# A change to a kernel

A Trainium2 kernel in raw Bass. Each change is traced through the code before it is run; then its result is given, and at the end why.

## The inputs

From the reference program:

~~~python
kernel_name = 'mk_vit_tower_cls_d1_tok_img768_r4_59e121'
~~~

The reference program's inputs, by name, type and shape:

~~~text
x: float32 [4, 3, 512, 192]
cls_tok: float32 [1, 1, 192]
L0_tok_freq_bands: float32 [6]
L0_tok_W: float32 [192, 6912]
L0_attn_norm1_w: float32 [192]
L0_attn_norm2_w: float32 [192]
L0_attn_wq: float32 [192, 512]
L0_attn_wk: float32 [192, 512]
L0_attn_wv: float32 [192, 192]
L0_attn_wo: float32 [192, 192]
L0_attn_bo: float32 [192]
L0_attn_u_param: float32 [8, 64]
L0_attn_v_param: float32 [8, 64]
L0_attn_w_pos: float32 [8, 64, 32]
L0_attn_w1: float32 [192, 384]
L0_attn_b1: float32 [384]
L0_attn_w2: float32 [384, 192]
L0_attn_b2: float32 [192]
L0_ffn_W1_w: float32 [192, 576]
L0_ffn_W1_b: float32 [576]
L0_ffn_W2_w: float32 [192, 192]
L0_ffn_W2_b: float32 [192]
L0_ffn_r_w: float32 [192, 8]
L0_ffn_r_b: float32 [8]
L0_ffn_fc_w: float32 [8, 192, 768]
L0_ffn_fc_b: float32 [8, 768]
L0_ffn_proj_w: float32 [8, 768, 192]
L0_ffn_proj_b: float32 [8, 192]
L0_ffn_ln1_w: float32 [192]
L0_ffn_ln1_b: float32 [192]
L0_ffn_ln2_w: float32 [192]
L0_ffn_ln2_b: float32 [192]
~~~

## The kernel

This version passes the check below. Parts that the changes do not touch are left out, as marked.

~~~python
from contextlib import ExitStack
import math
import numpy as np
import concourse.bass as bass
from concourse import mybir
ALU = mybir.AluOpType
ACT = mybir.ActivationFunctionType
AX = mybir.AxisListType
F32 = mybir.dt.float32
F32R = mybir.dt.float32r
BF16 = mybir.dt.bfloat16
U32 = mybir.dt.uint32
I32 = mybir.dt.int32
B = 4
N = 512
L = N + 1
D = 192
DC = D // 2
BANDS = 6
# ... lines 20 to 25 stand in the diff
TILES = [(t * TILE, min(TILE, L - t * TILE)) for t in range(5)]
NT = len(TILES)
WROWS = 112
H1, DK1, DV1, NPOS = 8, 64, 24, 32
REACH = 256
CHUNK, CHUNKS = 171, 3
POSW = (CHUNK - 1) * (CHUNKS - 1) + CHUNK
H2, DH2 = 12, 16
G4 = 4
VW = 32
FF1 = 2 * D
EXPERTS, TOPK, HID = 8, 2, 4 * D
HC = HID // 128
NO_SIGN = 0x7FFFFFFF
TWO_PI = 6.283185307179586
EPS = 1e-5
BIG = 1e30
GROUPS = [(c0, 2, f) for c0 in (0, 2) for f in range(BANDS)] + [(4, 1, j) for j in range(BANDS // 2)]
UNITS = [(c0 + i, f) for c0, n, f in GROUPS for i in range(n)]
NE = len(GROUPS)
NU = len(UNITS)
BLOCKS = ((0, 128), (128, 64))
# ... lines 48 to 51 left out
def embed_phase(nc, s):
    NF = 3
    sem = s.sem
# ... lines 55 to 57 left out
    consts_set, edges_set = sem("consts_set"), sem("edges_set")
    rounded, turn_done, aturn_done = sem("rounded"), sem("turn_done"), sem("aturn_done")
    sin_done, cos_done, feat_free, passed = sem("sin_done"), sem("cos_done"), sem("feat_free"), sem("turns_passed")
    w_hi, w_lo, hi_done, lo_done = sem("w_hi"), sem("w_lo"), sem("hi_done"), sem("feat_lo")
    pairs = [g for g in range(NE) if GROUPS[g][1] == 2]
    NPAIR = len(pairs)
    sums_done, tokens_done, stated, aggregated = sem("sums_done"), sem("tokens_done"), sem("stated"), sem("aggregated")
    rooted, inverted, y_ready, h1_ready = sem("rooted"), sem("inverted"), sem("y_ready"), sem("h1_ready")
    h1_flipped, h1_out, kept = sem("h1_flipped"), sem("h1_out"), sem("kept")
    cls_stated, cls_rooted, cls_rows, cls_flipped, cls_cols_set, cls_set = (
# ... lines 68 to 80 stand in the diff
        near = sb("near", [128, NF, 2, N], I32)
# ... lines 82 to 85 left out
        stats, mean_var = sb("stats", [128, 4, 6]), sb("mean_var", [128, 4, 2])
# ... lines 87 to 101 stand in the diff
        block = ctx.enter_context(nc.Block(no_gpsimd_drain=True))
# ... lines 103 to 108 stand in the diff
                    if g == max(0, GROUPS.index((c - c % 2, 2 if c < 4 else 1, 0)) - 3):
# ... lines 110 to 112 left out
                if g in pairs:
                    sp.dma_start(raw[:, g], s.d["tok_wT"][k0 + 2:k0 + 4].rearrange("k p n -> p k n")).then_inc(raw_in[g], 16)
                if g == 1:
                    sp.dma_start(s.ident[:, :], s.d["ident"]).then_inc(ident_in, 16)
                    sp.dma_start(norm1[:, :], s.d["norm1_cols"]).then_inc(cls_in, 16)
                    sp.dma_start(cls_row[:, 0, :], s.d["cls_row"]).then_inc(cls_in, 16)
                    sp.dma_start(b2_rows[:, :], s.d["m_b2_rows"]).then_inc(rows_in, 16)
# ... lines 120 to 125 stand in the diff
                    sp.dma_start(x[:, c, :], s.d["xT"][b, c]).then_inc(x_in[c], 16)
                    if b >= 2 and c == 1:
# ... lines 128 to 156 stand in the diff
                pool.wait_ge(tokens_done, b * 4 + 4)
                pool.wait_ge(kept, b * 16 + 16)
                pool.tensor_tensor(base[:, :, :], tokens[:, :, :], b2_rows[:, :].unsqueeze(1).broadcast_to([128, 4, D]), ALU.add).then_inc(base_set, 1)
        @block.vector
        def _(dve):
# ... lines 162 to 164 left out
            def whole(b, g, first):
                c0, n, f = GROUPS[g]
# ... lines 167 to 175 left out
            def reduce(b, g, first):
                c0, n, f = GROUPS[g]
# ... lines 178 to 212 left out
            def take_last_sums():
# ... lines 214 to 216 left out
                for m in range(4):
# ... lines 218 to 220 left out
                    dve.tensor_tensor(tokens[:, m, :], tokens[:, m, :], sums[m][:, D:2 * D], ALU.add).then_inc(tokens_done, 1)
# ... lines 222 to 225 left out
            def normalize_last():
# ... lines 227 to 230 left out
                dve.wait_ge(h1_flipped, i * 2 + 2)
# ... lines 232 to 239 stand in the diff
            def normalize(i):
# ... lines 241 to 244 left out
                for m in range(4):
                    dve.tensor_scalar(s.y[:, bass.ds(i, 1), m, :].rearrange("p b n -> p (b n)"), tokens[:, m, :], mean_var[:, m, 0:1], inv[:, 0, m:m + 1],
                                      ALU.subtract, ALU.mult).then_inc(y_ready, 1)
                dve.wait_ge(h1_flipped, i * 2 + 2)
# ... lines 249 to 254 stand in the diff
                dve.wait_ge(cls_stated, 1)
                dve.bn_aggr(cls_mean_var[:, :], cls_stats[:, :]).then_inc(cls_stated, 1)
            def cls_norm():
# ... lines 258 to 260 left out
                for k, row in enumerate((s.y_cls[:, :], cls_row[:, 1, :])):
                    dve.tensor_scalar(row, cls_row[:, 0, :], cls_mean_var[:, 0:1], cls_inv[:, k:k + 1],
# ... lines 263 to 268 stand in the diff
                        cls_norm()
                    reduce(b, g, first)
                    if g + 2 < NE:
                        whole(b, g + 2, first)
                    elif more:
                        whole(b + 1, g + 2 - NE, False)
                    absolute(b, g)
                    if g - 1 in pairs:
                        rest(b, g - 1)
                    if first and g in pairs:
                        split_weights(g)
                    if not first and g == 1:
# ... lines 281 to 302 stand in the diff
                n, r = GROUPS[g][1], g % NF
                act.wait_ge(turn_done, b * NE + g + 1)
                if g >= NF or not first:
                    act.wait_ge(feat_free, b * NE + g - NF + 1)
                act.activation(feat[:, r, 0, 0:n, :], turn[:, r, 0:n, :], ACT.Sin, scale=TWO_PI).then_inc(sin_done, 1)
                act.wait_ge(aturn_done, b * NE + g + 1)
                act.activation(feat[:, r, 1, 0:n, :], aturn[:, r, 0:n, :], ACT.Sin,
                               bias=half_pi[:, :], scale=-TWO_PI).then_inc(cos_done, 1)
            def split_weights(g):
                act.wait_ge(raw_in[g], 16)
                act.copy(w_parts[:, g, :, 0, :], raw[:, g]).then_inc(w_hi, 1)
            def first_parts(b, g):
# ... lines 315 to 317 left out
                act.copy(parts[:, r, 0], feat[:, r, :, 1, :]).then_inc(hi_done, 1)
            def take_roots(i):
                act.wait_ge(aggregated, i * 4 + 4)
                for k in range(2):
                    root = act.activation(roots[:, k, :], mean_var[:, :, 1], ACT.Sqrt, bias=eps[:, k:k + 1],
# ... lines 323 to 335 stand in the diff
                    for k in range(2):
                        root = act.activation(cls_roots[:, k:k + 1], cls_mean_var[:, 1:2], ACT.Sqrt, bias=eps[0:1, k:k + 1], scale=1.0 + EPS * k)
                    root.then_inc(cls_rooted, 1)
                group(0, g, True)
# ... lines 340 to 346 stand in the diff
                        first_parts(b, g)
                    if g == 3:
# ... lines 349 to 355 stand in the diff
            pe.sem_inc(h1_flipped, 2)
            def group(b, g, first):
# ... lines 358 to 395 left out
                else:
                    pe.wait_ge(sums_done, b * 4 + 4)
# ... lines 398 to 407 stand in the diff
            def last_groups(b):
# ... lines 409 to 417 left out
            def image(b, first, last=False):
                for g in range(NE - NF if last else NE):
                    group(b, g, first)
                    if not first and g == 6:
                        turn_h1(b - 1)
# ... lines 423 to 443 stand in the diff
    NG = H1 * NT
# ... lines 445 to 447 left out
    RT, MR, TT = 4, 5, LATE + 1
# ... lines 449 to 458 left out
    sem = lambda n: s.sem(f"a_{n}")
    (table_set, image_in, made, hi_done, prod_free, repeated_h, repeated_l, part1, rest1, part2, part3, stacked) = (
        sem("table_set"), sem("image_in"), sem("made"), sem("hi_done"),
        sem("prod_free"), sem("repeated_h"), sem("repeated_l"), sem("part1"), sem("rest1"), sem("part2"), sem("part3"),
        [sem(f"stacked{i}") for i in range(2)])
# ... lines 464 to 468 left out
    (total_inv, weighed, values_done, values_out, wo_done, image_done, pad_set) = (
        sem("total_inv"), sem("weighed"), sem("values_done"), sem("values_out"), sem("wo_done"), sem("image_done"),
        sem("pad_set"))
    PRODS = [("p", 0), ("p", 1), ("q", 0), ("k", 0), ("v", (0, 1)), ("v", (2, 3)), ("v", (4,))] + [
# ... lines 473 to 481 left out
    NP = len(PRODS)
    first_parts = lambda n: sum({"v": 0, "p": 1}.get(kind, 2) for kind, _ in PRODS[:n])
    NHI = first_parts(NP)
# ... lines 485 to 492 stand in the diff
        parts = sb("parts", [128, 2, 3, PADL], BF16)
        rest = sb("rest", [128, PADL])
        qpos = sb("qpos", [3 * NPOS, H1, PADL], BF16)
        pos = sb("pos", [TILE, RT, PADL])
        bias = sb("bias", [TILE, MR, PADL])
# ... lines 498 to 501 left out
        pairs = [(s.bank[2 * i], s.bank[2 * i + 1]) for i in range(4)]
        psum2 = lambda i, rows=128: s.psum[0:rows, 2 * i:2 * i + 2, 0:HALF]
        halves = lambda ap: ap.rearrange("p (w n) -> p w n", w=2)
# ... lines 505 to 513 left out
        def _(sp):
            def stack(i, hg):
                sp.wait_ge(part3, i * 2 + hg + 1)
                for j in range(G4):
                    for part in range(3):
                        sp.dma_start(qpos[NPOS * part:NPOS * part + NPOS, hg * G4 + j, :],
# ... lines 520 to 525 stand in the diff
                        if g >= RING:
                            sp.wait_ge(bias_in[(g - RING) % MR], 16 * (b * (NG // MR) + (g - RING) // MR + 1))
                            stand_alone(sp, passed)
                        if by_vector(g):
                            sp.wait_ge(pos_out_d, b * vector_parts(NG) + vector_parts(g + 1))
                        else:
                            sp.wait_ge(pos_out_a, b * scalar_parts(NG) + scalar_parts(g + 1))
                        sp.dma_start(s.shear[x, 0:r, L - 1 - REACH:L - 1 - REACH + L],
                                     pos[0:r, g % RT, 0:L]).then_inc(stored[x], 16)
                    if g >= LAG:
                        h = g - LAG
                        i0, r = TILES[h % NT]
                        x = h % RING
                        sp.wait_ge(stored[x], 16 * (b * (NG // RING) + h // RING + 1))
                        stand_alone(sp, passed)
                        if h >= MR:
                            sp.wait_ge(biased, b * NG + (h - MR) + 1)
                        row = s.shear.rearrange("x r c -> x (r c)")[x, L - 1 - i0:L - 1 - i0 + r * (s.PITCH - 1)]
                        sp.dma_start(bias[0:r, h % MR, 0:L],
                                     row.rearrange("(r c) -> r c", r=r)[:, 0:L]).then_inc(bias_in[h % MR], 16)
                if more:
                    stack(b + 1, 0)
                    stack(b + 1, 1)
                sp.wait_ge(biased, (b + 1) * NG)
                stand_alone(sp, passed)
# ... lines 551 to 556 left out
        def _(pool):
            pool.memset(bias[:, :, L:PADL], -BIG).then_inc(pad_set, 1)
            pool.memset(scores[:, :, PADL:NT * TILE], 0.0).then_inc(pad_set, 1)
# ... lines 560 to 565 stand in the diff
                stand_alone(pool, passed)
                pool.tensor_tensor(parts[:, p, 2, :], rest[:, :], parts[:, p, 1, :], ALU.subtract).then_inc(part3, 1)
            def image(b, more):
                for g in range(NG):
                    pool.wait_ge(total_inv, b * NG + g + 1)
                    stand_alone(pool, passed)
                    row = scores[0:TILES[g % NT][1], g % TT, 0:PADL]
                    pool.tensor_scalar(row, row, inv[0:TILES[g % NT][1], g % TT:g % TT + 1], 1.0, ALU.mult,
                                       ALU.mult).then_inc(weighed, 1)
                    if more and EARLY_TILES.get(g - 2) in (0, 1):
                        third_part(b + 1, EARLY_TILES[g - 2])
            third_part(0, 0)
            third_part(0, 1)
            with pool.Fori(0, B - 1) as b:
                image(b, True)
            image(B - 1, False)
        @block.tensor
# ... lines 583 to 602 stand in the diff
            def image(b, more):
# ... lines 604 to 611 left out
                def position(g):
                    h, t = divmod(g, NT)
                    i0, r = TILES[t]
# ... lines 615 to 652 left out
                def values(hg, w, jb, tiles):
# ... lines 654 to 661 left out
                    rows = TILES[jb][1]
# ... lines 663 to 669 left out
                def project(w):
                    pe.wait_ge(values_out, b * 4 + 2 + w + 1)
                    for j in range(2):
                        i0 = 1 + 128 * (2 * w + j)
                        for hg in range(2):
                            mm = pe.matmul(pairs[0][w][:, D * j:D * j + D], on[:, hg, i0:i0 + 128], wo[:, hg, :], start=hg == 0, stop=hg == 1)
                    mm.then_inc(wo_done, 1)
# ... lines 677 to 683 stand in the diff
                        pe.wait_ge(image_done, b * 2 + 2)
                    else:
                        pe.wait_ge(prod_free, b * NP + last_late(n, late_pair(n)) + 1)
# ... lines 687 to 690 left out
                def early_product(n, w):
# ... lines 692 to 697 stand in the diff
                    product(b + 1, n, early_pair(n, False), windows=(w,))
                for n in range(EARLY, NP):
# ... lines 700 to 732 left out
        def _(act):
            def take(i, n, pair, heads=(0, 1)):
                kind, p = PRODS[n]
                whole = psum2(pair)
                if kind == "v":
                    return
                act.wait_ge(made, i * NP + n + 1)
# ... lines 740 to 750 stand in the diff
                    for e in range(2):
                        h = 2 * p + e
                        act.wait_ge(hi_done, i * NHI + first_parts(n) + e + 1)
                        act.copy(kh[DK1:128, h, 0:PADL], kh[0:DK1, h, 0:PADL].bitcast(F32)).then_inc(repeated_h, 1)
            def second_part(i, p):
                act.wait_ge(rest1, i * 2 + p + 1)
                act.copy(parts[:, p, 1, :], rest[:, :]).then_inc(part2, 1)
            def image(b, more):
# ... lines 759 to 764 left out
                def put(g):
                    i0, r = TILES[g % NT]
# ... lines 767 to 769 left out
                    src = s.psum[0:TILE, 6, 0:3 * TILE].rearrange("p (j n) -> p j n", j=3)[:, :, 0:r]
# ... lines 771 to 815 left out
# ... lines 816 to 822 stand in the diff
                    second_part(0, PRODS[n][1])
                repeat(0, n)
            with act.Fori(0, B - 1) as b:
# ... lines 826 to 828 left out
            act.activation(s.idle[:, :], s.ident[:, 0:1], ACT.Sqrt)
# ... lines 830 to 838 stand in the diff
                dve.wait_ge(made, i * NP + n + 1)
# ... lines 840 to 846 stand in the diff
                    if p:
# ... lines 848 to 854 stand in the diff
                    for e in range(2):
                        h = 2 * p + e
# ... lines 857 to 864 stand in the diff
                        out.then_inc(prod_free, 1)
                        return
                    dve.wait_ge(s.lo_done, i * H1 + 2 * p + 2)
                    dve.sem_inc(prod_free, 1)
            def repeat(i, n):
                kind, p = PRODS[n]
                if kind == "k":
                    dve.wait_ge(s.lo_done, i * H1 + 2 * p + 2)
                    for e in range(2):
                        h = 2 * p + e
                        dve.tensor_copy(kl[DK1:128, h, 0:PADL], kl[0:DK1, h, 0:PADL].bitcast(F32)).then_inc(repeated_l, 1)
            def image(b, more):
# ... lines 877 to 882 left out
                def add_bias(g):
                    i0, r = TILES[g % NT]
# ... lines 885 to 912 left out
                for g in range(NG):
# ... lines 914 to 921 left out
                    if g >= 1:
# ... lines 923 to 930 stand in the diff
                if more:
# ... lines 932 to 934 left out
                for w in range(2):
                    dve.wait_ge(wo_done, b * 2 + w + 1)
# ... lines 937 to 943 stand in the diff
            with dve.Fori(0, B - 1) as b:
                image(b, True)
            image(B - 1, False)
def token_statistics(dve, s, b, c, stated, aggregated):
    n = BLOCKS[c][1]
    for half in range(2):
        dve.bn_stats(s.stats[0:n, c, half, :], s.yT[0:n, c, b, HALF * half:HALF * half + HALF - half]).then_inc(stated, 1)
    dve.wait_ge(stated, 4 * b + 2 * c + 2)
    dve.bn_aggr(s.mean_var[0:n, c, b, :], s.stats[0:n, c, :, :].rearrange("p a n -> p (a n)")).then_inc(aggregated, 1)
class GlobalNorm:
    def __init__(self, nc, s, ctx, tag, weight, bias):
        sem = lambda n: s.sem(f"{tag}_{n}")
        sb = lambda n, sh: ctx.enter_context(nc.sbuf_tensor(f"{tag}_{n}", sh, F32))
        self.s, self.weight, self.bias = s, weight, bias
# ... lines 958 to 963 left out
        self.scale, self.shift = sb("scale", [128, 2]), sb("shift", [128, 2])
# ... lines 965 to 967 left out
        for c, (_, n) in enumerate(BLOCKS):
# ... lines 969 to 971 left out
        for c, (_, n) in enumerate(BLOCKS):
# ... lines 973 to 999 left out
def tail_phase(nc, s):
    sem = lambda n: s.sem(f"t_{n}")
# ... lines 1002 to 1022 left out
    MC, DA = FF1 // 128, D + 1
# ... lines 1024 to 1027 left out
        sb = lambda n, sh, dt=F32: ctx.enter_context(nc.sbuf_tensor(f"t_{n}", sh, dt))
# ... lines 1029 to 1034 left out
        whole, hidden = sb("whole", [128, 2, MC, N // 2]), sb("hidden", [128, 2, 2, MC, N // 2], F32R)
# ... lines 1036 to 1044 left out
        rows, last_row = sb("rows", [128, B, 4, D]), sb("last_row", [1, B, D])
# ... lines 1046 to 1058 left out
        bank = s.bank
# ... lines 1060 to 1674 left out
def experts_phase(nc, s):
    sem = lambda n: s.sem(f"e_{n}")
# ... lines 1677 to 1689 left out
    GB = 3
    WIDE = HALF + 1
    PASSES, ITEMS = B * TOPK, B * TOPK * HC
    HALVES = (slice(0, HID // 2), slice(HID // 2, HID))
# ... lines 1694 to 1696 left out
        first, rest = signals
# ... lines 1698 to 1701 left out
        sb = lambda n, sh, dt=F32: ctx.enter_context(nc.sbuf_tensor(f"e_{n}", sh, dt))
        norm = GlobalNorm(nc, s, ctx, "g1", s.ln1_w, s.ln1_b)
        ones = sb("ones", [1, 128])
        mean = sb("mean", [128, 2, B])
        score, top = sb("score", [1, B, EXPERTS]), sb("top", [1, B, 8])
        index = sb("index", [1, B * 8], U32)
# ... lines 1708 to 1714 left out
        whole = sb("whole", [128, GB, PADL])
        hidden = sb("hidden", [128, 2, HC, PADL + 2], F32R)
        psum2 = lambda pair: s.psum[:, pair[0]:pair[0] + 2, 0:HALF]
        halves = lambda ap: ap.rearrange("p (w n) -> p w n", w=2)
# ... lines 1719 to 2014 left out
def output_phase(nc, s):
    sem = lambda n: s.sem(f"o_{n}")
# ... lines 2017 to 2019 left out
    with ExitStack() as ctx:
# ... lines 2021 to 2045 left out
        def _(pe):
            norm.tensor(pe)
            for n, (b, w) in enumerate(where):
# ... lines 2049 to 2052 left out
                for i in range(2):
                    i0 = 1 + 256 * w + 128 * i
# ... lines 2055 to 2061 left out
        def _(act):
            norm.scalar(act)
            act.wait_ge(norm.shifted, 1)
            for b in range(B):
                act.activation(s.yT[:, 0, b, :], s.yT[:, 0, b, :], ACT.Identity, bias=norm.shift[:, 0:1],
                               scale=norm.scale[:, 0:1]).then_inc(normed_a, 1)
            store(act, range(1, 2 * B, 2))
        @block.sync
        def _(sp):
            store(sp, range(0, 2 * B, 2))
# ... lines 2072 to 2085 stand in the diff
        s.d, s.out = d, d["out"]
        sb = lambda n, sh, dt=F32: ctx.enter_context(nc.sbuf_tensor(n, sh, dt))
# ... lines 2088 to 2095 left out
        s.sem = semaphore
        s.psum = ctx.enter_context(nc.psum_tensor("psum", [128, 8, 512], F32))
        s.bank = [s.psum[:, i, :] for i in range(8)]
        s.ident = sb("ident", [128, 128])
        s.RING, s.PITCH = 20, 2 * L
        s.shear = nc.dram_tensor("shear", [s.RING, TILE + 1, s.PITCH], F32).ap()
# ... lines 2102 to 2115 stand in the diff
        s.yT = sb("yT", [128, 2, B, PADL])
# ... lines 2117 to 2124 left out
def position_table():
# ... lines 2126 to 2131 left out
    whole = np.concatenate([near, near * np.sign(d)])
# ... lines 2133 to 2138 left out
def layouts(i):
# ... lines 2140 to 2159 left out
    a["tok_wT"] = wT.reshape(2 * NU, 128, D)
# ... lines 2161 to 2183 stand in the diff
    wo[0, 0, DV1] = np.asarray(i["L0_attn_bo"])
    a["a_wo"] = wo.reshape(2, 128, D).transpose(1, 0, 2)
# ... lines 2186 to 2197 left out
    w2[:, :, :D] = np.asarray(i["L0_ffn_W2_w"]).reshape(2, DC, D).transpose(1, 0, 2)
    a["c_w2"] = w2
# ... lines 2200 to 2208 stand in the diff
    for n in ("ln1_w", "ln1_b", "ln2_w", "ln2_b"):
# ... lines 2210 to 2216 left out
    a["ident"] = np.eye(128, dtype=f32)
    return {k: np.ascontiguousarray(v) for k, v in a.items()}
# ... lines 2219 to 2225 stand in the diff
        d[name] = nc.dram_tensor(f"in_{name}_dram", a.shape, mybir.dt.from_np(a.dtype), kind="ExternalInput").ap()
    d["out"] = nc.dram_tensor("out_0_dram", (B, L, D), F32, kind="ExternalOutput").ap()
# ... lines 2228 to 2230 left out
~~~

## The check

Each version is built for the chip and then run in the instruction-level simulator with its race detector on. The run must end, and the outputs must be finite and agree with the reference within bounds. A version can fail by a data race, a semaphore race, a deadlock, NaN or inf, wrong values, a read of memory that it has not written, or a refusal by the build. The simulator fills memory that was never written with NaN and refuses most reads of bytes that still belong to an earlier tile. The race detector takes semaphore waits and drains, with what follows from them, as order. Queue order serves between TensorE's matmuls and transposes, except in the row-tile case below; on another engine it does not order a compute instruction's write after an earlier compute instruction's read, whatever the distance. It also counts as data races, when nothing orders them, two engines on one PSUM bank and 32-partition quadrant, reads included; two matmuls from different row tiles of one tiling mode into one bank and quadrant; and two Pool instructions in which different Q7 cores both read or both write the same 16 partitions, the cores being counted from each operand's start partition. A wait on an engine's compute instruction covers its earlier compute instructions. Most reads of SBUF or PSUM bytes last written under another tensor's name are refused, padding included.

## Change 1, to the kernel above

~~~diff
--- before.py
+++ after.py
@@ -20,6 +20,7 @@
 XK = 3 * D
 PADL = L + 1
 HALF = PADL // 2
+PADX = PADL + 2
 WINS = 2 * B
 TOK = B * PADL
 TILE = 112
@@ -68,13 +69,21 @@
         sem("cls_stated"), sem("cls_rooted"), sem("cls_rows"), sem("cls_flipped"), sem("cls_cols_set"), sem("cls_set"))
     attn_in, merge_in, merged, merged_out = sem("attn_in"), sem("merge_in"), sem("merged"), sem("merged_out")
     rows_in, base_set = sem("rows_in"), sem("base_set")
+    h1_hi, h1_stored, x_first_in, attn_raw_in, attn_hi, attn_lo, merged_hi = (
+        sem("h1_hi"), sem("h1_stored"), sem("x_first_in"), sem("attn_raw_in"), sem("attn_hi"), sem("attn_lo"), sem("merged_hi"))
     last_group = [max(g for g, (c0, n, _) in enumerate(GROUPS) if c0 <= c < c0 + n) for c in range(5)]
     first_unit = [sum(n for _, n, _ in GROUPS[:g]) for g in range(NE)]
     with ExitStack() as ctx:
         sb = lambda n, sh, dt=F32: ctx.enter_context(nc.sbuf_tensor(n, sh, dt))
+        with nc.sbuf_tensor("x_first", [128, 3, PADX], F32) as x_first:
+            pass
+        place = sb("place", [128, 12 * 2 * D])
+        raw = place.rearrange("p (g j n) -> p g j n", g=NPAIR, j=2)
+        raw_q, raw_k = (place[:, 2 * H1 * DK1 * i:2 * H1 * DK1 * (i + 1)].rearrange("p (c n) -> p c n", c=2) for i in range(2))
+        raw_v = place[:, 4 * H1 * DK1:4 * H1 * DK1 + 2 * H1 * DV1].rearrange("p (c n) -> p c n", c=2)
         x = sb("x", [128, 5, N])
         w = sb("w", [128, 2 * NE, D])
-        raw = s.place.rearrange("p (g j n) -> p g j n", g=NPAIR, j=2)
+        h1x = sb("h1x", [128, 3, PADX], F32R)
         feat = sb("feat", [128, NF, 2, 2, N])
         w_parts = sb("w_parts", [128, NPAIR, 2, 2, D], F32R)
         parts = sb("parts", [128, NF, 2, 2, N], F32R)
@@ -87,15 +96,16 @@
         roots, inv = sb("roots", [128, 2, 4]), sb("inv", [128, 2, 4])
         half_pi, eps = sb("half_pi", [128, 1]), sb("eps", [128, 2])
         freq = sb("freq", [128, NU])
-        norm1 = sb("norm1", [DC, 2])
+        norm1 = sb("norm1", [128, 2])
         cls_row = sb("cls_row", [1, 2, D])
         cls_stats, cls_mean_var = sb("cls_stats", [1, 6]), sb("cls_mean_var", [1, 2])
         cls_roots, cls_inv = sb("cls_roots", [1, 2]), sb("cls_inv", [1, 2])
-        cls_col = sb("cls_col", [DC, 2])
+        cls_col = sb("cls_col", [128, 2])
         zero = sb("zero", [TILE, s.PITCH // 6])
         merge_flat = x.rearrange("p c n -> p (c n)")[0:DK1]
-        wqT = merge_flat[:, 0:H1 * 2 * (DC + 1)].rearrange("p (h c m) -> p h c m", h=H1, c=2)
-        wpos = merge_flat[:, H1 * 2 * (DC + 1):H1 * (2 * (DC + 1) + NPOS)].rearrange("p (h n) -> p h n", h=H1)
+        wqT = merge_flat[:, 0:H1 * 2 * 128].rearrange("p (h c m) -> p h c m", h=H1, c=2)
+        wpos = merge_flat[:, H1 * 2 * 128:H1 * (2 * 128 + NPOS)].rearrange("p (h n) -> p h n", h=H1)
+        vT = merge_flat[:, H1 * (2 * 128 + NPOS):H1 * (2 * 128 + NPOS) + H1]
         sums = [s.bank[i] for i in range(4)]
         flip = [s.bank[4 + i] for i in range(2)]
         cls_flip = s.bank[6]
@@ -103,6 +113,7 @@
         @block.sync
         def _(sp):
             sp.sem_inc(kept, 16)
+            sp.sem_inc(h1_stored, 16)
             sp.dma_start(freq[:, :], s.d["freq_cols"]).then_inc(freq_in, 16)
             for g in range(NE):
                 for c in range(5):
@@ -120,6 +131,12 @@
             def keep(b):
                 sp.wait_ge(base_set, b + 2)
                 sp.dma_start(s.h_kept[:, b], base[:, :, :]).then_inc(kept, 16)
+            def keep_h1(b):
+                sp.wait_ge(h1_out, b * 2 + 4)
+                if b == 0:
+                    sp.wait_ge(cls_set, 4)
+                    sp.wait_ge(edges_set, 2)
+                sp.dma_start(s.h1_kept[b], h1x[:, :, :].bitcast(F32)).then_inc(h1_stored, 16)
             for b in range(1, B):
                 for c in range(5):
                     sp.wait_ge(turn_done, b * NE - NE + last_group[c] + 1)
@@ -128,29 +145,38 @@
                         keep(b - 2)
                 if b == 1:
                     sp.wait_ge(w_lo, NPAIR)
-                    for dst, src in ((s.wq, "a_wq"), (s.wk, "a_wk"), (s.wv, "a_wv"), (s.wo, "a_wo"), (s.m_w2, "m_w2"), (s.m_w1, "m_w1"),
-                                     (s.raw_table, "a_table")):
+                    for dst, src in ((raw_q, "a_wq"), (raw_k, "a_wk"), (raw_v, "a_wv")):
+                        sp.dma_start(dst, s.d[src]).then_inc(attn_raw_in, 16)
+                    for dst, src in ((s.wo[:, :, :], "a_wo"), (s.m_w2, "m_w2"), (s.m_w1, "m_w1"), (s.raw_table, "a_table"),
+                                     (s.u_cols[:, :], "a_u_cols")):
                         sp.dma_start(dst, s.d[src]).then_inc(attn_in, 16)
-            sp.wait_ge(edges_set, 3)
+                else:
+                    keep_h1(b - 2)
+            sp.wait_ge(edges_set, 1)
             for r in range(s.RING):
                 sp.dma_start(s.shear[r, 0:TILE].rearrange("r (a c) -> r a c", a=6),
                              zero[:, :].unsqueeze(1).broadcast_to([TILE, 6, s.PITCH // 6])).then_inc(zeroed, 16)
             keep(B - 2)
+            sp.wait_ge(attn_lo, 3)
+            sp.dma_start(x_first[:, :, :], s.h1_kept[0]).then_inc(x_first_in, 16)
             sp.wait_ge(turn_done, B * NE)
             sp.dma_start(wqT, s.d["a_wqT"]).then_inc(merge_in, 16)
             sp.dma_start(wpos, s.d["a_wpos"]).then_inc(merge_in, 16)
+            sp.dma_start(vT, s.d["a_vT"]).then_inc(merge_in, 16)
+            keep_h1(B - 2)
             keep(B - 1)
-            sp.wait_ge(attn_in, 16 * 7)
+            keep_h1(B - 1)
+            sp.wait_ge(x_first_in, 16)
+            sp.wait_ge(h1_stored, 16 * B + 16)
+            sp.wait_ge(attn_in, 16 * 5)
             sp.wait_ge(zeroed, 16 * s.RING)
             sp.wait_ge(kept, 16 * B + 16)
         @block.gpsimd
         def _(pool):
             pool.memset(zero[:, :], 0.0).then_inc(edges_set, 1)
             pool.wait_ge(edges_set, 1)
-            pool.memset(s.h1T[DC:DC + 1, :, :, :], 1.0).then_inc(edges_set, 1)
+            pool.memset(h1x[:, :, L:PADX].bitcast(F32), 0.0).then_inc(edges_set, 1)
             pool.wait_ge(edges_set, 2)
-            pool.memset(s.h1T[0:DC, :, :, L:PADL], 0.0).then_inc(edges_set, 1)
-            pool.wait_ge(edges_set, 3)
             pool.sem_inc(base_set, 1)
             pool.wait_ge(rows_in, 16)
             for b in range(B):
@@ -232,8 +258,9 @@
                 for m in range(4):
                     dve.tensor_scalar(h1_tok[:, m, :], tokens[:, m, :], mean_var[:, m, 0:1], inv[:, 1, m:m + 1],
                                       ALU.subtract, ALU.mult).then_inc(h1_ready, 1)
-                dve.wait_ge(merged, 1)
-                dve.tensor_copy(s.wqpos[:, :, :], s.psum[0:DC + 1, 0:2, 0:H1 * NPOS]).then_inc(merged_out, 1)
+                dve.wait_ge(merged_hi, 1)
+                dve.tensor_tensor(s.wqpos[:, 1], s.psum[:, 0:2, 0:H1 * NPOS], s.wqpos[:, 0].bitcast(F32), ALU.subtract).then_inc(merged_out, 1)
+                dve.tensor_copy(s.v_cols[:, :], s.bank[2][:, 0:2]).then_inc(merged_out, 1)
                 for m in range(4):
                     dve.tensor_scalar(s.y[:, i, m, :], tokens[:, m, :], mean_var[:, m, 0:1], inv[:, 0, m:m + 1],
                                       ALU.subtract, ALU.mult).then_inc(y_ready, 1)
@@ -249,6 +276,17 @@
                 for m in range(4):
                     dve.tensor_scalar(h1_tok[:, m, :], tokens[:, m, :], mean_var[:, m, 0:1], inv[:, 1, m:m + 1],
                                       ALU.subtract, ALU.mult).then_inc(h1_ready, 1)
+            def rest_h1(i):
+                dve.wait_ge(h1_hi, i * 2 + 1)
+                dve.scalar_tensor_tensor(out=h1x[:, 1, 1:L], in0=flip[0], scalar=norm1[:, 0:1], in1=h1x[:, 0, 1:L].bitcast(F32),
+                                         op0=ALU.mult, op1=ALU.subtract).then_inc(h1_out, 1)
+                dve.wait_ge(h1_hi, i * 2 + 2)
+                dve.scalar_tensor_tensor(out=h1x[64:128, 2, 1:L], in0=flip[1][0:64, :], scalar=norm1[0:64, 1:2],
+                                         in1=h1x[0:64, 2, 1:L].bitcast(F32), op0=ALU.mult, op1=ALU.subtract).then_inc(h1_out, 1)
+            def rest_attn(n):
+                dve.wait_ge(attn_hi, n + 1)
+                raw_part, parts_of = ((raw_q, s.wq), (raw_k, s.wk), (raw_v, s.wv))[n]
+                dve.tensor_tensor(parts_of[:, 1], raw_part, parts_of[:, 0].bitcast(F32), ALU.subtract).then_inc(attn_lo, 1)
             def cls_statistics():
                 dve.wait_ge(cls_in, 32)
                 dve.bn_stats(cls_stats[:, :], cls_row[:, 0, :]).then_inc(cls_stated, 1)
@@ -263,6 +301,10 @@
                                       ALU.subtract, ALU.mult).then_inc(cls_rows, 1)
             def image(b, first=False, more=True):
                 for g in range(NE):
+                    if not first and g == 12:
+                        rest_h1(b - 1)
+                    if not more and g in (6, 8, 10):
+                        rest_attn((6, 8, 10).index(g))
                     if first and g == 4:
                         cls_statistics()
                     if first and g == 8:
@@ -281,22 +323,29 @@
                         take_sums(b - 1)
                     if not first and g == 4:
                         normalize(b - 1)
+            dve.sem_inc(h1_out, 2)
             dve.wait_ge(freq_in, 16)
             whole(0, 0, True)
             whole(0, 1, True)
             image(0, first=True)
             dve.wait_ge(cls_flipped, 1)
-            dve.tensor_copy(cls_col[:, :], cls_flip[0:DC, 0:2]).then_inc(cls_cols_set, 1)
-            dve.wait_ge(cls_cols_set, 1)
-            for c in range(2):
-                dve.tensor_scalar(s.h1T[0:DC, c, :, 0:1], cls_col[:, c:c + 1].unsqueeze(2).broadcast_to([DC, B, 1]), norm1[:, c:c + 1],
-                                  None, ALU.mult).then_inc(cls_set, 1)
+            dve.tensor_copy(cls_col[:, 0:1], cls_flip[:, 0:1]).then_inc(cls_cols_set, 1)
+            dve.tensor_copy(cls_col[0:64, 1:2], cls_flip[0:64, 1:2]).then_inc(cls_cols_set, 1)
+            dve.wait_ge(cls_cols_set, 2)
+            dve.tensor_scalar(h1x[:, 0, 0:1], cls_col[:, 0:1], norm1[:, 0:1], None, ALU.mult).then_inc(cls_set, 1)
+            dve.tensor_scalar(h1x[0:64, 2, 0:1], cls_col[0:64, 1:2], norm1[0:64, 1:2], None, ALU.mult).then_inc(cls_set, 1)
             dve.wait_ge(cls_set, 2)
+            dve.scalar_tensor_tensor(out=h1x[:, 1, 0:1], in0=cls_col[:, 0:1], scalar=norm1[:, 0:1], in1=h1x[:, 0, 0:1].bitcast(F32),
+                                     op0=ALU.mult, op1=ALU.subtract).then_inc(cls_set, 1)
+            dve.scalar_tensor_tensor(out=h1x[64:128, 2, 0:1], in0=cls_col[0:64, 1:2], scalar=norm1[0:64, 1:2],
+                                     in1=h1x[0:64, 2, 0:1].bitcast(F32), op0=ALU.mult, op1=ALU.subtract).then_inc(cls_set, 1)
+            dve.wait_ge(cls_set, 4)
             with dve.Fori(1, B - 1) as b:
                 image(b)
             image(B - 1, more=False)
             take_last_sums()
             normalize_last()
+            rest_h1(B - 1)
         @block.scalar
         def _(act):
             def group(b, g, first):
@@ -323,13 +372,16 @@
                                           scale=1.0 + EPS * k)
                 root.then_inc(rooted, 1)
             def take_h1(i):
-                for c in range(2):
+                act.wait_ge(h1_stored, i * 16 + 16)
+                for c, (_, rows) in enumerate(BLOCKS):
                     act.wait_ge(h1_flipped, i * 2 + 2 + c + 1)
-                    act.activation(s.h1T[0:DC, c, bass.ds(i, 1), 1:L].rearrange("p b n -> p (b n)"), flip[c][0:DC, :], ACT.Copy,
-                                   scale=norm1[:, c:c + 1]).then_inc(h1_out, 1)
+                    act.activation(h1x[0:rows, 2 * c, 1:L], flip[c][0:rows, :], ACT.Copy, scale=norm1[0:rows, c:c + 1]).then_inc(h1_hi, 1)
+            def split_attn(n):
+                act.wait_ge(attn_raw_in, 48)
+                raw_part, parts_of = ((raw_q, s.wq), (raw_k, s.wk), (raw_v, s.wv))[n]
+                act.copy(parts_of[:, 0], raw_part).then_inc(attn_hi, 1)
             act.wait_ge(consts_set, 3)
             act.sem_inc(rooted, 1)
-            act.sem_inc(h1_out, 2)
             for g in range(NE):
                 if g == 6:
                     act.wait_ge(cls_stated, 2)
@@ -340,7 +392,7 @@
                 if g in pairs:
                     split_weights(g)
                     first_parts(0, g)
-            with act.Fori(1, B) as b:
+            def image(b, last):
                 for g in range(NE):
                     group(b, g, False)
                     if g in pairs:
@@ -349,7 +401,14 @@
                         take_roots(b - 1)
                     if g == 10:
                         take_h1(b - 1)
+                    if last and g in (4, 6, 8):
+                        split_attn((4, 6, 8).index(g))
+            with act.Fori(1, B - 1) as b:
+                image(b, False)
+            image(B - 1, True)
             take_roots(B - 1)
+            act.wait_ge(merged, 1)
+            act.copy(s.wqpos[:, 0], s.psum[:, 0:2, 0:H1 * NPOS]).then_inc(merged_hi, 1)
             take_h1(B - 1)
         @block.tensor
         def _(pe):
@@ -398,10 +457,11 @@
                     pe.sem_inc(feat_free, 1)
             def turn_over(i, src, out, ready, flipped, free, freed):
                 pe.wait_ge(free, freed)
-                for c in range(2):
+                for c, (c0, rows) in enumerate(BLOCKS):
                     for m in range(4):
-                        pe.wait_ge(ready, i * 4 + m + 1)
-                        mm = pe.transpose(out[c][0:DC, 128 * m:128 * m + 128], src[:, m, DC * c:DC * c + DC], s.ident[:, :])
+                        if c == 0:
+                            pe.wait_ge(ready, i * 4 + m + 1)
+                        mm = pe.transpose(out[c][0:rows, 128 * m:128 * m + 128], src[:, m, c0:c0 + rows], s.ident[:, :])
                     mm.then_inc(flipped, 1)
             def turn_h1(i):
                 turn_over(i, h1_tok, flip, h1_ready, h1_flipped, h1_out, i * 2 + 2)
@@ -423,21 +483,24 @@
                     if first and g == 10:
                         pe.wait_ge(ident_in, 16)
                         pe.wait_ge(cls_rows, 2)
-                        for c in range(2):
-                            mm = pe.transpose(cls_flip[0:DC, c:c + 1], cls_row[:, 1, DC * c:DC * c + DC], s.ident[0:1, 0:1])
+                        for c, (c0, rows) in enumerate(BLOCKS):
+                            mm = pe.transpose(cls_flip[0:rows, c:c + 1], cls_row[:, 1, c0:c0 + rows], s.ident[0:1, 0:1])
                         mm.then_inc(cls_flipped, 1)
             image(0, True)
-            pe.wait_ge(cls_cols_set, 1)
+            pe.wait_ge(cls_cols_set, 2)
             with pe.Fori(1, B - 1) as b:
                 image(b, False)
             image(B - 1, False, last=True)
             last_groups(B - 1)
-            pe.wait_ge(merge_in, 32)
+            pe.wait_ge(merge_in, 48)
             pe.wait_ge(tokens_done, 4 * B)
             for c in range(2):
                 for h in range(H1):
-                    mm = pe.matmul(s.bank[c][0:DC + 1, NPOS * h:NPOS * h + NPOS], wqT[:, h, c, :], wpos[:, h, :],
-                                   start=True, stop=True)
+                    pe.matmul(s.bank[c][:, NPOS * h:NPOS * h + NPOS], wqT[:, h, c, :], wpos[:, h, :], start=True, stop=True)
+            for h in range(H1):
+                r = NPOS * (h % G4)
+                mm = pe.matmul(s.bank[2][r:r + NPOS, h // G4:h // G4 + 1], wpos[:, h, :], vT[:, h:h + 1], start=True, stop=True,
+                               skip_group_check=True)
             mm.then_inc(merged, 1)
             turn_h1(B - 1)
 def attention_phase(nc, s):
@@ -485,8 +548,10 @@
     with ExitStack() as ctx:
         sb = lambda n, sh, dt=F32: ctx.enter_context(nc.sbuf_tensor(f"a_{n}", sh, dt))
         wq, wk, wv, wqpos, wo = s.wq, s.wk, s.wv, s.wqpos, s.wo
+        with nc.sbuf_tensor("a_x_in", [128, 3, PADX], F32) as x_place:
+            pass
+        x = sb("x", [128, 3, PADX], F32R)
         table = sb("table", [3 * NPOS, POSW + 1], BF16)
-        h1 = sb("h1", [DC + 1, 2, PADL])
         v = sb("v", [TILE, NT, H1 * VW])
         q = sb("q", [128, H1, PADL], F32R)
         kh, kl = sb("kh", [128, H1, PADL + 2], F32R), sb("kl", [128, H1, PADL + 2], F32R)
@@ -520,6 +585,9 @@
                                      parts[NPOS * j:NPOS * j + NPOS, hg, part, :]).then_inc(stacked[hg], 16)
             def image(b, more):
                 for g in range(NG + LAG):
+                    if more and g == 8:
+                        sp.wait_ge(made, b * NP + NP)
+                        sp.dma_start(x_place[:, :, :], s.h1_kept[bass.ds(b + 1, 1)].rearrange("b p c n -> p (b c) n")).then_inc(image_in, 16)
                     if g < NG:
                         i0, r = TILES[g % NT]
                         x = g % RING
@@ -560,6 +628,9 @@
             pool.memset(kh[:, :, PADL:PADL + 2].bitcast(F32), 0.0).then_inc(pad_set, 1)
             pool.memset(kl[:, :, PADL:PADL + 2].bitcast(F32), 0.0).then_inc(pad_set, 1)
             pool.memset(probsT[:, :, :, L:PADL], 1.0).then_inc(pad_set, 1)
+            pool.memset(v[:, :, :], 0.0).then_inc(pad_set, 1)
+            pool.wait_ge(pad_set, 6)
+            pool.memset(v[:, :, DV1:DV1 + 1], 1.0).then_inc(pad_set, 1)
             def third_part(i, p):
                 pool.wait_ge(rest1, i * 2 + p + 1)
                 pool.wait_ge(part2, i * 2 + p + 1)
@@ -583,20 +654,17 @@
         def _(pe):
             def product(i, n, pair, between=lambda w: None, windows=(0, 1)):
                 kind, p = PRODS[n]
+                wt = {"p": wqpos, "q": wq, "k": wk, "v": wv}[kind]
                 for w in windows:
                     out = pairs[pair][w]
-                    for c in range(2):
-                        rows = DC + c
-                        if kind == "v":
-                            if w < len(p):
+                    if kind != "v" or w < len(p):
+                        for t, (weight, c, part) in enumerate(((0, 0, 0), (0, 0, 1), (1, 0, 0), (0, 1, 2), (1, 1, 2))):
+                            if kind == "v":
                                 i0, r = TILES[p[w]]
-                                mm = pe.matmul(out[0:r, 0:H1 * VW], h1[0:rows, c, i0:i0 + r], wv[0:rows, c, :],
-                                               start=c == 0, stop=c == 1)
-                        else:
-                            wt = {"p": wqpos, "q": wq, "k": wk}[kind]
-                            x = s.h1T[0:rows, c, bass.ds(i, 1), w * HALF:w * HALF + HALF].rearrange("p b n -> p (b n)")
-                            mm = pe.matmul(out[:, 0:HALF], wt[0:rows, c, 128 * p:128 * p + 128], x,
-                                           start=c == 0, stop=c == 1)
+                                mm = pe.matmul(out[0:r, 0:H1 * DV1], x[:, part, i0:i0 + r], wt[:, weight, c, :], start=t == 0, stop=t == 4)
+                            else:
+                                mm = pe.matmul(out[:, 0:HALF + 1], wt[:, weight, c, 128 * p:128 * p + 128],
+                                               x[:, part, w * HALF:w * HALF + HALF + 1], start=t == 0, stop=t == 4)
                     if w:
                         mm.then_inc(made, 1)
                     between(w)
@@ -677,7 +745,6 @@
                 def late_product(n):
                     if n == EARLY:
                         pe.wait_ge(prod_free, EARLY)
-                        pe.wait_ge(image_in, b + 1)
                     elif late_pair(n) == 2:
                         wait_position_out(AHEAD)
                     elif last_late(n, late_pair(n)) is None:
@@ -692,6 +759,7 @@
                     if w == 0 and n:
                         pe.wait_ge(prod_free, b * NP + NP + n)
                     elif w == 0:
+                        pe.wait_ge(image_in, b * 16 + 16)
                         wait_position_out(NG)
                     elif n == 0:
                         pe.wait_ge(values_out, b * 4 + 2)
@@ -740,11 +808,15 @@
                 if kind == "p":
                     if not isinstance(i, int):
                         act.wait_ge(stacked[p], 16 * 3 * G4 * i)
-                    act.copy(halves(parts[:, p, 0, :]), whole).then_inc(hi_done, 1)
+                    act.activation(halves(parts[:, p, 0, :]), whole, ACT.Identity, bias=s.v_cols[:, p:p + 1]).then_inc(hi_done, 1)
                     return
                 for e in heads:
-                    dst = (q if kind == "q" else kh)[0:DK1, 2 * p + e, 0:PADL]
-                    act.copy(halves(dst), whole[DK1 * e:DK1 * e + DK1]).then_inc(hi_done, 1)
+                    h = 2 * p + e
+                    dst, src = (q if kind == "q" else kh)[0:DK1, h, 0:PADL], whole[DK1 * e:DK1 * e + DK1]
+                    if kind == "q":
+                        act.activation(halves(dst), src, ACT.Identity, bias=s.u_cols[DK1 * e:DK1 * e + DK1, h:h + 1]).then_inc(hi_done, 1)
+                    else:
+                        act.copy(halves(dst), src).then_inc(hi_done, 1)
             def repeat(i, n):
                 kind, p = PRODS[n]
                 if kind == "k":
@@ -816,7 +888,7 @@
                 values_copy(1, 1)
                 act.wait_ge(values_out, b * 4 + 3)
                 act.copy(s.on_cls[:, :, bass.ds(b, 1)], on[:, :, 0:1]).then_inc(cls_kept, 1)
-            act.wait_ge(pad_set, 5)
+            act.wait_ge(pad_set, 7)
             for n in range(EARLY):
                 take(0, n, early_pair(n, True))
                 if PRODS[n][0] == "p":
@@ -830,9 +902,7 @@
         @block.vector
         def _(dve):
             dve.tensor_copy(table[:, :], s.raw_table).then_inc(table_set, 1)
-            dve.wait_ge(pad_set, 5)
-            def load_image(i):
-                dve.tensor_copy(h1[:, :, :], s.h1T[:, :, bass.ds(i, 1), :].rearrange("p c b n -> p c (b n)")).then_inc(image_in, 1)
+            dve.wait_ge(pad_set, 7)
             def take(i, n, pair):
                 kind, p = PRODS[n]
                 whole = psum2(pair)
@@ -840,7 +910,8 @@
                 if kind == "v":
                     for w, t in enumerate(p):
                         r = TILES[t][1]
-                        out = dve.tensor_copy(v[0:r, t, :], pairs[pair][w][0:r, 0:H1 * VW])
+                        out = dve.tensor_copy(v[0:r, t, :].rearrange("p (h n) -> p h n", h=H1)[:, :, 0:DV1],
+                                              pairs[pair][w][0:r, 0:H1 * DV1].rearrange("p (h n) -> p h n", h=H1))
                     out.then_inc(prod_free, 1)
                 elif kind == "p":
                     dve.wait_ge(hi_done, i * NHI + first_parts(n) + 1)
@@ -848,7 +919,8 @@
                         dve.wait_ge(part3, i * 2 + p)
                     elif not isinstance(i, int):
                         dve.wait_ge(part3, i * 2)
-                    dve.tensor_tensor(halves(rest[:, :]), whole, halves(parts[:, p, 0, :]), ALU.subtract).then_inc(rest1, 1)
+                    dve.scalar_tensor_tensor(out=halves(rest[:, :]), in0=whole, scalar=s.v_cols[:, p:p + 1], in1=halves(parts[:, p, 0, :]),
+                                             op0=ALU.add, op1=ALU.subtract).then_inc(rest1, 1)
                     dve.wait_ge(rest1, i * 2 + p + 1)
                     dve.sem_inc(prod_free, 1)
                 else:
@@ -857,8 +929,12 @@
                         dve.wait_ge(hi_done, i * NHI + first_parts(n) + e + 1)
                         first = (q if kind == "q" else kh)[0:DK1, h, 0:PADL]
                         second = q[DK1:128, h, 0:PADL] if kind == "q" else kl[0:DK1, h, 0:PADL]
-                        out = dve.tensor_tensor(halves(second), whole[DK1 * e:DK1 * e + DK1],
-                                                halves(first.bitcast(F32)), ALU.subtract)
+                        src = whole[DK1 * e:DK1 * e + DK1]
+                        if kind == "q":
+                            out = dve.scalar_tensor_tensor(out=halves(second), in0=src, scalar=s.u_cols[DK1 * e:DK1 * e + DK1, h:h + 1],
+                                                           in1=halves(first.bitcast(F32)), op0=ALU.add, op1=ALU.subtract)
+                        else:
+                            out = dve.tensor_tensor(halves(second), src, halves(first.bitcast(F32)), ALU.subtract)
                         if kind == "k":
                             out.then_inc(s.lo_done, 1)
                     if kind == "q":
@@ -923,8 +999,6 @@
                         invert(g - 1)
                     if more and g - 2 in EARLY_TILES:
                         take(b + 1, EARLY_TILES[g - 2], 2)
-                    if more and g == 29:
-                        load_image(b + 1)
                 invert(NG - 1)
                 put(NG - 3)
                 put(NG - 2)
@@ -937,7 +1011,6 @@
                     stand_alone(dve, passed)
                     y = s.y[:, bass.ds(b, 1), 2 * w:2 * w + 2, :].rearrange("p b m n -> p (b m) n")
                     dve.tensor_tensor(y, pairs[0][w][:, 0:2 * D].rearrange("p (m n) -> p m n", m=2), y, ALU.add).then_inc(image_done, 1)
-            load_image(0)
             for n in range(EARLY):
                 take(0, n, early_pair(n, True))
                 repeat(0, n)
@@ -2072,14 +2145,6 @@
             sp.wait_ge(cls_summed, 1)
             sp.dma_start(s.out[:, 0, :], s.h_cls[:, :]).then_inc(stored, 16)
             sp.wait_ge(stored, 16 * (2 * B + 1))
-def carve(flat):
-    taken = [0]
-    def room(rows, *shape):
-        start = taken[0]
-        taken[0] += math.prod(shape)
-        part = flat[0:rows, start:taken[0]]
-        return part.rearrange("p (a b) -> p a b", a=shape[0]) if len(shape) == 2 else part
-    return room
 def program(nc, d):
     with ExitStack() as ctx:
         s = Shared()
@@ -2102,14 +2167,13 @@
         s.h_kept = nc.dram_tensor("h_kept", [128, B, 4, D], F32).ap()
         s.lo_done = s.sem("lo_done")
         s.y, s.y_cls, s.on_cls = sb("y", [128, B, 4, D]), sb("y_cls", [1, D]), sb("on_cls", [128, 2, B])
-        s.h1T_place = sb("h1T", [128, 2, B, PADL])
-        s.h1T = s.h1T_place[0:DC + 1]
+        s.h1_kept = nc.dram_tensor("h1_kept", [B, 128, 3, PADX], F32).ap()
         s.m_w1, s.idle = sb("m_w1", [WROWS, 2, FF1])[:, :, :], sb("idle", [128, 1])
-        s.place = sb("place", [128, 12 * 2 * D])
-        room = carve(s.place)
-        s.wq, s.wk, s.wv = room(WROWS, 2, H1 * DK1), room(WROWS, 2, H1 * DK1), room(WROWS, 2, H1 * VW)
-        s.wqpos, s.wo = room(DC + 1, 2, H1 * NPOS), room(128, 2, D)
-        s.raw_table, s.m_w2 = room(3 * NPOS, POSW + 1), room(128, FF1 // 128, D)
+        s.wq, s.wk = sb("wq", [128, 2, 2, H1 * DK1], F32R), sb("wk", [128, 2, 2, H1 * DK1], F32R)
+        s.wv, s.wqpos = sb("wv", [128, 2, 2, H1 * DV1], F32R), sb("wqpos", [128, 2, 2, H1 * NPOS], F32R)
+        s.u_cols, s.v_cols = sb("u_cols", [128, H1]), sb("v_cols", [128, 2])
+        s.wo, s.raw_table = sb("wo", [128, 2, D]), sb("raw_table", [3 * NPOS, POSW + 1])[:, :]
+        s.m_w2 = sb("m_w2", [128, FF1 // 128, D])[:, :, :]
         embed_phase(nc, s)
         attention_phase(nc, s)
         free_semaphores()
@@ -2161,23 +2225,21 @@
     a["freq_cols"] = freq
     a["cls_row"] = np.asarray(i["cls_tok"]).reshape(1, D)
     cols = lambda k: np.asarray(i[k]).reshape(2, DC).T
-    a["norm1_cols"] = cols("L0_attn_norm1_w")
+    def repeated(k):
+        k = np.asarray(k, f32)
+        return np.stack([k[:128], np.concatenate([k[128:], k[128:]])], axis=1)
+    a["norm1_cols"] = repeated(i["L0_attn_norm1_w"])
     def with_row(k, row, m):
         t = np.zeros((WROWS, 2, m), f32)
         t[:DC] = np.asarray(k).reshape(2, DC, m).transpose(1, 0, 2)
         t[DC, 1] = row
         return t
-    a["a_wq"] = with_row(i["L0_attn_wq"], np.asarray(i["L0_attn_u_param"]).ravel(), H1 * DK1)
-    a["a_wk"] = with_row(i["L0_attn_wk"], 0, H1 * DK1)
-    wv = np.zeros((D, H1, VW), f32)
-    wv[:, :, :DV1] = np.asarray(i["L0_attn_wv"]).reshape(D, H1, DV1)
-    ones = np.zeros((H1, VW), f32)
-    ones[0, DV1] = 1
-    a["a_wv"] = with_row(wv.reshape(D, H1 * VW), ones.ravel(), H1 * VW)
-    wqT = np.zeros((DK1, H1, 2, DC + 1), f32)
-    wqT[:, :, :, :DC] = np.asarray(i["L0_attn_wq"]).reshape(2, DC, H1, DK1).transpose(3, 2, 0, 1)
-    wqT[:, :, 1, DC] = np.asarray(i["L0_attn_v_param"]).T
-    a["a_wqT"] = wqT
+    for n in ("wq", "wk", "wv"):
+        a["a_" + n] = repeated(i["L0_attn_" + n])
+    a["a_u_cols"] = np.tile(np.asarray(i["L0_attn_u_param"]).T, (2, 1))
+    wqT = np.asarray(i["L0_attn_wq"]).reshape(D, H1, DK1).transpose(2, 1, 0)
+    a["a_wqT"] = np.stack([wqT[:, :, :128], np.concatenate([wqT[:, :, 128:], wqT[:, :, 128:]], axis=2)], axis=2)
+    a["a_vT"] = np.asarray(i["L0_attn_v_param"]).T
     a["a_wpos"] = np.asarray(i["L0_attn_w_pos"]).transpose(1, 0, 2)
     wo = np.zeros((2, G4, VW, D), f32)
     wo[:, :, :DV1] = np.asarray(i["L0_attn_wo"]).reshape(2, G4, DV1, D)
@@ -2200,9 +2262,6 @@
     def blocks(k):
         k = np.asarray(k, f32)
         return np.stack([k[:128], np.concatenate([k[128:], np.zeros_like(k[128:])])], axis=1)
-    def repeated(k):
-        k = np.asarray(k, f32)
-        return np.stack([k[:128], np.concatenate([k[128:], k[128:]])], axis=1)
     a["c_b2"] = blocks(i["L0_ffn_W2_b"])
     head = np.arange(DC) // DH2
     a["c_mask"] = np.where(head[:, None] == head[None], 0, -BIG).astype(f32)
@@ -2219,7 +2278,7 @@
 def kernel(**inputs):
     import concourse.bacc as bacc
     from concourse.bass_utils import run_bass_kernel_spmd
-    nc = bacc.Bacc("TRN2", target_bir_lowering=False, num_devices=1)
+    nc = bacc.Bacc("TRN2", target_bir_lowering=False, num_devices=1, dynamic_dma_scratch_size=1024)
     arrays, d = {}, {}
     for name, a in layouts(inputs).items():
         arrays[f"in_{name}_dram"] = a
~~~

### Trace

1. The diff, in order.
- Constants: `PADX = PADL + 2` = 516.
- Embed semaphores: `h1_hi, h1_stored, x_first_in, attn_raw_in, attn_hi, attn_lo, merged_hi`.
- Embed buffers: `x_first` opened and closed; `place` becomes local; `raw_q/raw_k/raw_v`; `h1x`; 128-row `norm1` and `cls_col`; new `wqT/wpos/vT` views of `x`.
- SP: `keep_h1`, raw weights on `attn_raw_in`, the `x_first` load. Pool: memset of `h1x` columns 513..515.
- DVE: `rest_h1`, `rest_attn`, class column, `wqpos` remainder, `v_cols`. ACT: `take_h1`, `split_attn`, `wqpos` first part.
- PE: transposes in blocks of 128 and 64; merge products in banks 0 to 2.
- Attention: `a_x_in`/`x` replace `h1`; SP loads each next image; five-term products; `u_cols`/`v_cols` added at evacuation; `v` ones column; `load_image` removed.
- Program and layouts: separate `wq, wk, wv, wqpos, u_cols, v_cols`; DRAM `h1_kept`; DMA scratch 1024.

2. Views. `raw_q` takes floats 0..1023, `raw_k` 1024..2047, `raw_v` 2048..2431, inside `place`'s 4608. `wqT` takes 2048, `wpos` 256 and `vT` 8 floats: 2312 of `x`'s 2560. `a_wqT` is stacked to [64, 8, 2, 128], matching its view. These fit.

3. Is `flip` reused too early? `dve.sem_inc(h1_out, 2)` opens it, and `turn_h1(i)` waits for 2i+2. `rest_h1(i)` adds two after `h1_hi` 2i+1 and 2i+2, so both the ACT and DVE reads are done. While DVE reads bank 4, ACT may read bank 5: different banks. Closed by `dve.wait_ge(h1_hi, i * 2 + 1)`.

4. `h1x` reuse: `h1_stored` starts at 16 and `take_h1(i)` waits for 16i+16. i=0 passes; i=1 needs 32, after store 0; i=3 needs 64, after store 2. `keep_h1(0)` waits `h1_out` 4 plus `cls_set` 4 and `edges_set` 2, so column 0 and the padding are in. NE is 15; store 0 is issued once image 2's last `x` load is released at `turn_done` 30, and `take_h1(1)` comes in image 2 at g=10. No circular wait: image 2's inputs are issued before `keep_h1(0)`.

5. Does the `x_first` load order itself after store 0? SP waits only `attn_lo` 3. That comes from DVE after `attn_hi` 3, from ACT in image 3; ACT had already waited `h1_stored` 32 in `take_h1(1)`. The chain orders it. The same wait frees `raw_q` and `raw_k`, whose first 6192 bytes it covers if the allocation restarts there.

6. Merge: `pe.wait_ge(tokens_done, 4 * B)` frees banks 0 to 3. The vector products write bank 2 at partitions 0, 32, 64, 96, columns 0 and 1, all from row tile 0. Head h+4's start clears bits of the quadrant, not data, as the Trainium skill's PSUM page states. ACT waits `merged`, and DVE waits `merged_hi`, so they do not meet in banks 0 and 1. `v_cols` is fully written.

7. Class column: `cls_flip[:, 0:1]` and `[0:64, 1:2]` read exactly the transposed rows. `cls_cols_set` 2 and `cls_set` 2 separate the dependent DVE instructions.

8. Attention padding: `pad_set` reaches 6 with the `v` memset and 7 with the ones column, and both takers wait for 7. All heads have a one in column 24, but `wo` has `bo` only at `wo[0, 0, DV1]`. The value is unchanged.

9. Products: the five terms are hi·hi, hi·lo and lo·hi for 128 rows, then both weight parts against the stacked block 2. Window 1 reads columns 257..514, inside 516. Output is 258 floats, within one bank. The later image load waits `made` b·NP+NP, and PE waits `image_in` 16(b+1). Lines 700 to 732 that place the late products are left out, so whether SP waits there longer than the rings allow cannot be shown.

10. Operand starts of the new `scalar_tensor_tensor` instructions.
- `rest_h1`, first: `norm1[:, 0:1]` and `h1x[:, 0, ...]` both start at 0.
- `rest_h1`, second: `norm1[0:64]` and `h1x[0:64]` start at 0; `flip[1]` is PSUM; the output at 64 is not an input.
- Class forms: `cls_col`, `norm1` and `h1x` inputs all start at 0.
- `rest`: `v_cols[:, p:p + 1]` and `parts` start at 0.

11. The query form: `scalar=s.u_cols[DK1 * e:DK1 * e + DK1, h:h + 1], in1=halves(first.bitcast(F32))`, with `first = (q if kind == "q" else kh)[0:DK1, h, 0:PADL]`. For e=0 both SBUF inputs start at 0. For e=1, h=1, the scalar starts at partition 64 and `in1` at 0; `in0` is PSUM at 64. Does a matching PSUM input excuse it? The skill's VectorE page says the compiler back end compares the start partitions of the SBUF inputs of `scalar_tensor_tensor`, pointer scalar included, and refuses with NCC_IBIR297 when they differ. Its exemption is for a scalar in PSUM; `u_cols` is `sb("u_cols", [128, H1])`, in SBUF. The duplicated rows of `np.tile(..., (2, 1))` match the scalar to `in0`, not to `in1`. This instruction is traced for every q product, first in `take(0, n, ...)` for `("q", 0)`. The ACT form has only PSUM input plus bias, so it is not this case.

12. A second suspicion: who writes the bytes of attention's `x` under that name? The tensor is `a_x`; its bytes are written under `x_first` in embed and `a_x_in` through `x_place`. No printed line writes `a_x`, while PE reads `x[:, part, ...]` as matmul operands. The check refuses most reads of bytes last written under another tensor's name. This too stands as a fault, met only once the simulator reaches the first product in attention.

13. Space: the local sets are partly left out, so no total can be formed; the scratch reduction works toward fitting.

14. Ranking: the ordering of the stores, loads and PSUM banks closes. Two faults remain. The scalar at partition 64 beside an SBUF tensor at partition 0 in one `scalar_tensor_tensor` is found when the kernel is built, before any read runs; the read across names would follow in simulation. The forecast is a refusal by the build, with the foreign-name read as the next likely result if the build lets the operand through.

Verdict before the run: the build refuses it (chance of passing: 22 in 100).

### Result

The version read memory that it had not written, or went out of bounds.

~~~text
RuntimeError: Attempt to read data for sbuf tensor a_x (id: 51) accessed memory that's potentially conflicting with
  - x_first (line 78, 
~~~

## Trying a fix

Step 12 found this: `a_x` (id 51) is read while its bytes were last written under `x_first` (line 78; the message is cut there). Loads through `x_place` would repeat it. A repair needs a writer named `x`: an in-place rounding copy, signalled to PE.

~~~diff
--- before.py
+++ after.py
@@ -77,5 +77,5 @@
         sb = lambda n, sh, dt=F32: ctx.enter_context(nc.sbuf_tensor(n, sh, dt))
         with nc.sbuf_tensor("x_first", [128, 3, PADX], F32) as x_first:
-            pass
+            s.x_first = x_first
         place = sb("place", [128, 12 * 2 * D])
         raw = place.rearrange("p (g j n) -> p g j n", g=NPAIR, j=2)
@@ -549,6 +549,5 @@
         sb = lambda n, sh, dt=F32: ctx.enter_context(nc.sbuf_tensor(f"a_{n}", sh, dt))
         wq, wk, wv, wqpos, wo = s.wq, s.wk, s.wv, s.wqpos, s.wo
-        with nc.sbuf_tensor("a_x_in", [128, 3, PADX], F32) as x_place:
-            pass
+        x_place, x_set = s.x_first, sem("x_set")
         x = sb("x", [128, 3, PADX], F32R)
         table = sb("table", [3 * NPOS, POSW + 1], BF16)
@@ -653,4 +652,5 @@
         @block.tensor
         def _(pe):
+            pe.wait_ge(x_set, 1)
             def product(i, n, pair, between=lambda w: None, windows=(0, 1)):
                 kind, p = PRODS[n]
@@ -760,5 +760,5 @@
                         pe.wait_ge(prod_free, b * NP + NP + n)
                     elif w == 0:
-                        pe.wait_ge(image_in, b * 16 + 16)
+                        pe.wait_ge(x_set, b + 2)
                         wait_position_out(NG)
                     elif n == 0:
@@ -904,4 +904,9 @@
             dve.tensor_copy(table[:, :], s.raw_table).then_inc(table_set, 1)
             dve.wait_ge(pad_set, 7)
+            def load_image(i):
+                if not isinstance(i, int):
+                    dve.wait_ge(image_in, i * 16)
+                dve.tensor_copy(x[:, :, :], x_place[:, :, :]).then_inc(x_set, 1)
+            load_image(0)
             def take(i, n, pair):
                 kind, p = PRODS[n]
@@ -1000,4 +1005,6 @@
                     if more and g - 2 in EARLY_TILES:
                         take(b + 1, EARLY_TILES[g - 2], 2)
+                    if more and g == 20:
+                        load_image(b + 1)
                 invert(NG - 1)
                 put(NG - 3)
~~~

Every load is read under `x_first` and rewritten at the same place as `x`, so PE reads its own tensor's bytes. `made`, `image_in` and `x_set` chain load, copy and products. Tile 20 likely precedes the first early product, which awaits all 40 position tiles. The untested wait at SP's `g == 8`, the different operand starts of step 11, and one more semaphore remain as risks; passing is somewhat less likely than not. Chance of passing: 48 in 100.

The patched version passed the check.

The run confirms that `a_x`, once written by DVE, is accepted; the patched version was not run on a chip. If the places coincide, the copy rewrites the same already rounded values and mainly quiets the check. Products now wait for it. "An in-place rounding copy" is one repair, not a need. `g == 20` rested on left-out lines.

## Why change 1 failed

The rule is the check's: most reads of SBUF or PSUM bytes last written under another tensor's name are refused. Before the change, products read `s.h1T`, or `h1`, which `load_image` wrote under its own name.

Only the checker objects, if the two places start alike, which the shapes and scope order make likely: the bytes are the same, and SP waits `x_first_in` 16. Mostly, then, the repair satisfies the check.

The trace in hindsight. Step 14 went wrong as a forecast of this check: it has step 11's operand starts found when the kernel is built. It took the compiler back end's NCC_IBIR297 test of `scalar=s.u_cols[DK1 * e:DK1 * e + DK1, h:h + 1]` against `in1` for a refusal by the check's own build. Step 11's operand reading, partition 64 against 0 in SBUF, is right, and the skill's VectorE page does say the back end refuses it. Yet the run got past the build to a memory read, and the patched version keeps the same line and passes. So the check's build did not refuse this line.

Step 14 also ranked step 12 second. The check's text states the name rule outright, while it names no back-end verifier. Comparing those two footings would have put step 12 first.

Step 4's semaphore counts recount correctly: three stores and the initial 16 give 64. Step 9 left open whether SP's wait at `g == 8` could block the rings; the patched version keeps that wait and ran to the end.

Step 8 misread the ones column. `v` is `[TILE, NT, H1 * VW]`, so `v[:, :, DV1:DV1 + 1]` is one column, 24, of the flat head axis: only head 0 gets a one, as in the old weights' `ones[0, DV1] = 1`. Its conclusion that the value is unchanged still holds.

To carry over. When a place is allocated again under a new name, between phases or within one, check that every byte read there, padding included, was last written under the name that reads it. Rank a rule the check states above a back-end refusal that the check's build may not apply.
